# A change to a kernel

A Trainium2 kernel in raw Bass. Each change is traced through the code before it is run; then its result is given, and at the end why.

## The inputs

From the reference program:

~~~python
kernel_name = 'mk_decoder_postln_d1_seqx_r4_02fa18'
~~~

The reference program's inputs, by name, type and shape:

~~~text
x: float32 [32, 256, 256]
ctx_1024: float32 [32, 77, 256]
L0_attn_qkv_w: float32 [48, 256]
L0_attn_qkv_b: float32 [48]
L0_attn_proj_w: float32 [256, 256]
L0_attn_proj_b: float32 [256]
L0_ffn_bn_gamma: float32 [256]
L0_ffn_bn_beta: float32 [256]
L0_ffn_w_q: float32 [2048, 256]
L0_ffn_keys_p: float32 [8, 64, 2, 128]
L0_ffn_down: float32 [16384, 256]
L0_ffn_up: float32 [16384, 256]
~~~

## The kernel

This version passes the check below. Parts that the changes do not touch are left out, as marked.

~~~python
from contextlib import ExitStack
import concourse.bass as bass
from concourse import mybir
F32 = mybir.dt.float32
I32 = mybir.dt.int32
U32 = mybir.dt.uint32
ALU = mybir.AluOpType
ACT = mybir.ActivationFunctionType
AX = mybir.AxisListType
P = 128
BIG = 1e30
TINY = 1e-30
EPS = 1e-5
def decoder_layer(nc, x, xT, ctx_rows_d, ctx_cols_d, wqkvT_d, bqkv_d, projT_d, projb_d, gamma_d, beta_d, wq_d,
                  keysT_d, table_d, out_d):
    NB, S2, C = ctx_rows_d.shape
    T = x.shape[0] // NB
    NT = T // P
    CC = C // P
    HS = wqkvT_d.shape[1] // 3
    NHEAD = C // HS
    TILES = x.shape[0] // P
    KD, NPH, NK = keysT_d.shape
    NH = NPH // 2
    K = 8
    NE, W2 = table_d.shape
    NG = 4
    RG = (S2 + NG - 1) // NG
    RP = NG * RG
    W = T + 1
    SLOTS = 4
    assert NB == P // NG and C == T == 2 * P and W2 == 2 * C and NK == 64 and KD == P and NH == 2 * SLOTS
    ctx = ExitStack()
    with ctx:
        def sb(name, shape, dt=F32):
            return ctx.enter_context(nc.sbuf_tensor(name, shape, dt))
        def sem(name):
            return ctx.enter_context(nc.semaphore(name))
        x1_d = nc.dram_tensor("x1_scratch", (x.shape[0], C), F32, kind="Internal").ap()
        x2_d = nc.dram_tensor("x2_scratch", (x.shape[0], C), F32, kind="Internal").ap()
        dist_d = nc.dram_tensor("dist_scratch", (NB, RP * T), F32, kind="Internal").ap()
        bank = [ctx.enter_context(nc.psum_tensor(f"bank{i}", [P, 512], F32)) for i in range(8)]
        ident = sb("ident", [P, P])
        iota_i = sb("iota_i", [P, T], I32)
        iota = sb("iota", [P, T])
        iota8 = sb("iota8", [P, K])
        causal = sb("causal", [P, NT, P])
        ones = sb("ones", [P, RP])
        fold = sb("fold", [P, NB])
        wqk = sb("wqk", [P, CC, 48])
        wv = sb("wv", [P, CC, HS])
        bias_qk = sb("bias_qk", [48, 1])
        bias_v = sb("bias_v", [P, HS])
        proj = sb("proj", [HS + 1, C])
        gamma = sb("gamma", [P, CC])
        beta = sb("beta", [P, CC])
        keymap = sb("keymap", [P, CC, NPH * NK])
        ctx_rows = sb("ctx_rows", [RP, NB, C])
        ctx_norm = sb("ctx_norm", [RP, NB])
        bn = sb("bn", [P, CC, NB, 6])
        bn_mv = sb("bn_mv", [P, CC, 2])
        bn_scale = sb("bn_scale", [P, CC])
        bn_shift = sb("bn_shift", [P, CC])
        bn_tmp = sb("bn_tmp", [P, CC])
        eps_col = sb("eps_col", [P, 1])
        w_in = sem("w_in")
        wq_in = sem("wq_in")
        ctx_in = sem("ctx_in")
        consts = sem("consts")
        setup_v = sem("setup_v")
        keymap_mm = sem("keymap_mm")
        keymap_done = sem("keymap_done")
        x_in = [sem(f"x_in{i}") for i in range(2)]
        p_in = sem("p_in")
        xT_in = [sem(f"xT_in{i}") for i in range(2)]
        qkv_mm = sem("qkv_mm")
        qk_ready = sem("qk_ready")
        v_ready = sem("v_ready")
        wei_mm = sem("wei_mm")
        weid_ready = sem("weid_ready")
        weio_ready = sem("weio_ready")
        head_mm = sem("head_mm")
        head_ready = sem("head_ready")
        attn_mm = sem("attn_mm")
        sum_done = sem("sum_done")
        var_ready = sem("var_ready")
# ... lines 87 to 96 left out
        dist_out = [sem(f"dist_out{i}") for i in range(2)]
        cost_in = [sem(f"cost_in{g}") for g in range(NG)]
        table_init = sem("table_init")
        path_init = sem("path_init")
# ... lines 101 to 137 left out
        def rest(eng, spare):
            eng.sem_inc(spare, 1)
        def later(b, n):
            return not (isinstance(b, int) and b < n)
        def pipeline(eng, stages, peel, total=NB):
            def step(i, par):
                for stage, lag in stages:
                    if lag is None:
                        stage()
                        continue
                    b = i - lag
                    if not isinstance(b, int) or 0 <= b < total:
                        stage(b, (par + lag) % 2)
            for i in range(peel):
                step(i, i % 2)
            with eng.Fori(peel // 2, total // 2) as j:
                for par in range(2):
                    step(2 * j + par, par)
            for i in range(total, total + max(lag or 0 for _, lag in stages)):
                step(i, i % 2)
        def dmas(b, par):
            return 8 * (b - par) + 16
        with ExitStack() as st:
            def sa(name, shape, dt=F32):
                return st.enter_context(nc.sbuf_tensor(name, shape, dt))
            projT = sa("projT", [HS, C * NHEAD])
            ctx_cols = sa("ctx_cols", [P, CC, NB, S2])
            ctxm2 = sa("ctxm2", [P, 2, CC, RP])
            x_sb = sa("x_sb", [P, 2, NT, C])
            xT_sb = sa("xT_sb", [P, 2, CC, T])
            qT = sa("qT", [HS, 2, T])
            kT = sa("kT", [HS, 2, T])
            v_sb = sa("v_sb", [P, 2, NT, HS])
            weiT = sa("weiT", [P, 2, 3, P])
            headT = sa("headT", [HS + 1, 2, T])
            y1 = sa("y1", [P, 2, NT, C])
            st1 = sa("st1", [P, 2, NT, 6])
# ... lines 175 to 182 left out
            sq_scr = sa("sq_scr", [RP, 8, C])
            ps_qk, ps_v = bank[0][0:48, 0:T], bank[6][:, 0:NT * HS].rearrange("p (t d) -> p t d", t=NT)
            ps_wei = bank[1][:, 0:3 * P].rearrange("p (k t) -> p k t", k=3)
            ps_head = bank[2][0:HS, 0:T]
            ps_attn = bank[3][:, :].rearrange("p (t c) -> p t c", t=NT)
            ps_x1T = bank[4][:, :].rearrange("p (c t) -> p c t", c=CC)
            ps_dist = bank[5][0:RP, 0:T]
            block = st.enter_context(nc.Block())
            xb = x.rearrange("(b t p) c -> b p t c", b=NB, t=NT)
            x1b = x1_d.rearrange("(b t p) c -> b p t c", b=NB, t=NT)
            xTb = xT.rearrange("(k p) (b t) -> b p k t", k=CC, b=NB)
            @block.sync
            def _(sp):
                def one(ap, b):
                    return ap[bass.ds(b, 1)].rearrange("a p t c -> (a p) t c")
                def load_xT(b, par):
                    if isinstance(b, int) and b == 1:
                        for dst, src in ((projT[:, :], projT_d), (proj[HS:HS + 1, :], projb_d),
                                         (gamma[:, :], gamma_d), (beta[:, :], beta_d)):
                            sp.dma_start(dst, src).then_inc(p_in, 16)
                    if isinstance(b, int) and b == 2:
                        sp.wait_ge(consts, 6)
                        sp.dma_start(ctx_rows[0:S2, :, :], ctx_rows_d.rearrange("b s c -> s b c"))\
                            .then_inc(ctx_in, 16)
                        sp.dma_start(ctx_cols[:, :, :, :], ctx_cols_d.rearrange("(k p) b s -> p k b s", k=CC))\
                            .then_inc(ctx_in, 16)
                    if later(b, 2):
                        sp.wait_ge(qkv_mm, b - 1)
                    sp.dma_start(xT_sb[:, par], one(xTb, b)).then_inc(xT_in[par], 16)
                def load_x(b, par):
                    if later(b, 2):
                        sp.wait_ge(sum_done, b - 1)
                    sp.dma_start(x_sb[:, par], one(xb, b)).then_inc(x_in[par], 16)
                def store_x1(b, par):
                    sp.wait_ge(x1_ready, b + 1)
                    sp.dma_start(one(x1b, b), x1_sb[:, par]).then_inc(x1_out[par], 16)
                def store_dist(b, par):
                    sp.wait_ge(root_ready, b + 1)
                    sp.dma_start(dist_d[bass.ds(b, 1)].rearrange("a (i j) -> (a i) j", i=RP),
                                 dist_sb[:, par]).then_inc(dist_out[par], 16)
                for dst, src in ((wqk[:, :, 0:HS], wqkvT_d[:, 0:HS].rearrange("(k p) d -> p k d", k=CC)),
                                 (wqk[:, :, 32:32 + HS], wqkvT_d[:, HS:2 * HS].rearrange("(k p) d -> p k d", k=CC)),
                                 (wv[:, :, :], wqkvT_d[:, 2 * HS:].rearrange("(k p) d -> p k d", k=CC)),
                                 (bias_qk[0:HS, :], bqkv_d[0:HS]), (bias_qk[32:32 + HS, :], bqkv_d[HS:2 * HS]),
                                 (bias_v[:, :], bqkv_d[2 * HS:].rearrange("d a -> a d").to_broadcast([P, HS]))):
                    sp.dma_start(dst, src).then_inc(w_in, 16)
                pipeline(sp, [(load_xT, 0), (load_x, 5), (store_x1, 7), (store_dist, 11)], 14)
                for par in range(2):
                    sp.wait_ge(x1_out[par], 16 * NB // 2)
                    sp.wait_ge(dist_out[par], 16 * NB // 2)
            @block.gpsimd
            def _(pool):
                pool.memset(wqk[:, :, HS:32], 0.0)
                pool.memset(ones[:, :], 1.0)
                pool.memset(headT[:, :, :], 1.0)
                pool.memset(ctxm2[:, :, :, :], 0.0)
                pool.memset(eps_col[:, :], EPS)
                pool.memset(ident[:, :], 0.0)
                pool.memset(causal[:, :, :], 1.0)
                pool.iota(iota_i[:, :], [[1, T]], base=0, channel_multiplier=0)
                pool.drain()
                pool.affine_select(out=ident[:, :], in_=ident[:, :], compare_op=ALU.not_equal, fill=1.0, base=0,
                                   pattern=[[-1, P]], channel_multiplier=1)
                pool.affine_select(out=causal[:, :, :], in_=causal[:, :, :], compare_op=ALU.is_ge, fill=0.0,
                                   base=0, pattern=[[0, NT], [1, P]], channel_multiplier=-1)
                pool.drain()
                pool.memset(ctx_rows[64:RP, :, :], 0.0)
                pool.drain()
                pool.nop().then_inc(consts, 6)
                def squares(b, par):
                    pool.wait_ge(x1T_ready, b + 1)
                    pool.tensor_tensor(x1sq[:, :, :], x1T[:, par], x1T[:, par], ALU.mult)
                    pool.drain()
                    if later(b, 2):
                        pool.wait_ge(dist_mm, b - 1)
                    pool.tensor_tensor(x1sum[:, par, :], x1sq[:, 0, :], x1sq[:, 1, :], ALU.add).then_inc(sq_ready, 1)
                    pool.drain()
                pipeline(pool, [(squares, 0)], 2)
            @block.tensor
            def _(pe):
                def qkv(b, par):
                    pe.wait_ge(xT_in[par], dmas(b, par))
                    if later(b, 1):
                        pe.wait_ge(qk_ready, b)
                        pe.wait_ge(v_ready, b)
                    for c in range(CC):
                        pe.matmul(ps_qk, wqk[:, c, :], xT_sb[:, par, c, :], start=(c == 0), stop=(c == CC - 1))
                    for t in range(NT):
                        for c in range(CC):
                            mm = pe.matmul(ps_v[:, t, :], xT_sb[:, par, c, t * P:(t + 1) * P], wv[:, c, :],
                                           start=(c == 0), stop=(c == CC - 1))
                    mm.then_inc(qkv_mm, 1)
                def wei(b, par):
                    pe.wait_ge(qk_ready, b + 1)
                    if later(b, 1):
                        pe.wait_ge(weio_ready, b)
                    pe.matmul(ps_wei[:, 0, :], kT[:, par, P:T], qT[:, par, P:T], start=True, stop=True)
                    pe.matmul(ps_wei[:, 1:3, :].rearrange("p k t -> p (k t)"), kT[:, par, 0:P], qT[:, par, :],
                              start=True, stop=True).then_inc(wei_mm, 1)
                def head(b, par):
                    pe.wait_ge(v_ready, b + 1)
                    pe.wait_ge(weid_ready, b + 1)
                    pe.wait_ge(weio_ready, b + 1)
                    if later(b, 1):
                        pe.wait_ge(head_ready, b)
                    pe.matmul(ps_head, v_sb[:, par, 0, :], weiT[:, par, 1:3, :].rearrange("p k t -> p (k t)"),
                              start=True, stop=False)
                    pe.matmul(ps_head[:, P:T], v_sb[:, par, 1, :], weiT[:, par, 0, :], start=False, stop=True)\
                        .then_inc(head_mm, 1)
                def attn(b, par):
                    pe.wait_ge(head_ready, b + 1)
                    if later(b, 1):
                        pe.wait_ge(sum_done, b)
                    for t in range(NT):
                        mm = pe.matmul(ps_attn[:, t, :], headT[:, par, t * P:(t + 1) * P], proj[:, :],
                                       start=True, stop=True)
                    mm.then_inc(attn_mm, 1)
                def turn_x1(b, par):
                    pe.wait_ge(x1_ready, b + 1)
                    if later(b, 1):
                        pe.wait_ge(x1T_ready, b)
                    for c in range(CC):
                        for t in range(NT):
                            mm = pe.transpose(ps_x1T[:, c, t * P:(t + 1) * P], x1_sb[:, par, t, c * P:(c + 1) * P],
                                              ident[:, :])
                    mm.then_inc(x1T_mm, 1)
                def dist(b, par):
                    pe.wait_ge(ctxm2_ready, b + 1)
                    pe.wait_ge(x1T_ready, b + 1)
                    if later(b, 1):
                        pe.wait_ge(dist_ready, b)
                    for c in range(CC):
                        pe.matmul(ps_dist, ctxm2[:, par, c, :], x1T[:, par, c, :], start=(c == 0), stop=False)
                    pe.wait_ge(sq_ready, b + 1)
                    pe.matmul(ps_dist, ones[:, :], x1sum[:, par, :], start=False, stop=True).then_inc(dist_mm, 1)
                pe.wait_ge(consts, 6)
                pe.wait_ge(w_in, 16 * 6)
                pe.wait_ge(setup_v, 1)
                pipeline(pe, [(qkv, 0), (wei, 1), (head, 2), (attn, 3), (turn_x1, 6), (dist, 7)], 10)
            @block.scalar
            def _(act):
                def qk(b, par):
                    act.wait_ge(qkv_mm, b + 1)
                    if later(b, 2):
                        act.wait_ge(wei_mm, b - 1)
                    act.activation(qT[:, par, :], ps_qk[0:HS, :], ACT.Identity, bias=bias_qk[0:HS, :])
                    act.activation(kT[:, par, :], ps_qk[32:32 + HS, :], ACT.Identity, bias=bias_qk[32:32 + HS, :])\
                        .then_inc(qk_ready, 1)
                def wei_off(b, par):
                    act.wait_ge(weid_ready, b + 1)
                    act.wait_ge(wei_mm, b + 1)
                    if later(b, 2):
                        act.wait_ge(head_mm, b - 1)
                    act.activation(weiT[:, par, 2, :], ps_wei[:, 2, :], ACT.Copy).then_inc(weio_ready, 1)
                def x1_cols(b, par):
                    act.wait_ge(x1T_mm, b + 1)
                    if later(b, 2):
                        act.wait_ge(dist_mm, b - 1)
                        act.wait_ge(sq_ready, b - 1)
                    act.activation(x1T[:, par], ps_x1T[:, :, :], ACT.Copy).then_inc(x1T_ready, 1)
                def ctx_scale(b, par):
                    if not later(b, 1):
                        act.wait_ge(ctx_in, 32)
                    if later(b, 2):
                        act.wait_ge(dist_mm, b - 1)
                    rest(act, act_rests)
                    act.activation(ctxm2[:, par, :, 0:S2],
                                   ctx_cols[:, :, bass.ds(b, 1), :].rearrange("p k a s -> p k (a s)"),
                                   ACT.Copy, scale=-2.0).then_inc(ctxm2_ready, 1)
                def head(b, par):
                    act.wait_ge(head_mm, b + 1)
                    if later(b, 2):
                        act.wait_ge(attn_mm, b - 1)
                    act.activation(headT[0:HS, par, :], ps_head, ACT.Copy).then_inc(head_ready, 1)
                def std(b, par):
                    act.wait_ge(var_ready, b + 1)
                    act.activation(sd1[:, par, :], mv1[:, par, :, 1], ACT.Sqrt, bias=eps_col[:, :])\
                        .then_inc(std_ready, 1)
                def root(b, par):
                    act.wait_ge(dist_ready, b + 1)
                    act.activation(dist_sb[:, par, :], dist_sb[:, par, :], ACT.Sqrt).then_inc(root_ready, 1)
                act.wait_ge(consts, 6)
                act.wait_ge(w_in, 96)
                pipeline(act, [(qk, 0), (head, 2), (std, 4), (wei_off, 1), (ctx_scale, 6), (x1_cols, 6), (root, 9)], 12)
            @block.vector
            def _(dve):
                def v(b, par):
                    dve.wait_ge(qkv_mm, b + 1)
                    if later(b, 2):
                        dve.wait_ge(head_mm, b - 1)
                    dve.tensor_tensor(v_sb[:, par], ps_v, bias_v[:, None, :].to_broadcast([P, NT, HS]), ALU.add)\
                        .then_inc(v_ready, 1)
                def wei_diag(b, par):
                    dve.wait_ge(wei_mm, b + 1)
                    if later(b, 2):
                        dve.wait_ge(head_mm, b - 1)
                    dve.tensor_tensor(weiT[:, par, 0:2, :], ps_wei[:, 0:2, :], causal[:, :, :], ALU.mult)\
                        .then_inc(weid_ready, 1)
                def dist(b, par):
                    dve.wait_ge(dist_mm, b + 1)
                    if later(b, 2):
                        dve.wait_ge(dist_out[par], dmas(b, par) - 16)
                    dve.tensor_scalar(dist_sb[:, par, :], ps_dist, ctx_norm[:, bass.ds(b, 1)], TINY, ALU.add, ALU.max)\
                        .then_inc(dist_ready, 1)
                def residual(b, par):
                    dve.wait_ge(attn_mm, b + 1)
                    dve.wait_ge(x_in[par], dmas(b, par))
                    dve.tensor_tensor(y1[:, par], ps_attn, x_sb[:, par], ALU.add).then_inc(sum_done, 1)
                def recip(b, par):
                    dve.wait_ge(std_ready, b + 1)
                    dve.reciprocal(rs1[:, par, :], sd1[:, par, :])
                def settle():
                    dve.drain()
                def stats(b, par):
                    for t in range(NT):
                        dve.bn_stats(out=st1[:, par, t, :], in_=y1[:, par, t, :])
                def aggr(b, par):
                    for t in range(NT):
                        last = dve.bn_aggr(out=mv1[:, par, t, :], in_=st1[:, par, t, :])
                    last.then_inc(var_ready, 1)
                def scale(b, par):
                    if later(b, 2):
                        dve.wait_ge(x1_out[par], dmas(b, par) - 16)
                        dve.wait_ge(x1T_mm, b - 1)
                    for t in range(NT):
                        last = dve.tensor_scalar(x1_sb[:, par, t, :], y1[:, par, t, :], mv1[:, par, t, 0:1],
                                                 rs1[:, par, t:t + 1], ALU.subtract, ALU.mult)
                    last.then_inc(x1_ready, 1)
                def norms(b, par):
                    if not later(b, 1):
                        dve.wait_ge(ctx_in, 32)
                    if isinstance(b, int) and b < NB // 8:
                        for k in range(8 * b, 8 * b + 8):
                            dve.tensor_tensor_reduce(out=sq_scr[:, k % 8, :], in0=ctx_rows[:, k, :],
                                                     in1=ctx_rows[:, k, :], scale=1.0, scalar=0.0, op0=ALU.mult,
                                                     op1=ALU.add, accum_out=ctx_norm[:, k:k + 1])
                dve.wait_ge(consts, 6)
                dve.wait_ge(w_in, 96)
                dve.wait_ge(p_in, 64)
                dve.tensor_copy(iota[:, :], iota_i[:, :])
                dve.tensor_copy(iota8[:, :], iota_i[:, 0:K])
                dve.tensor_reduce(fold[:, :], ident[:, :].rearrange("p (g b) -> p b g", g=NG), AX.X, ALU.add)
                dve.tensor_reduce(proj[0:HS, :], projT[:, :].rearrange("d (c h) -> d c h", h=NHEAD), AX.X, ALU.add)\
                    .then_inc(setup_v, 1)
                pipeline(dve, [(residual, 4), (recip, 5), (dist, 8), (v, 0), (wei_diag, 1), (settle, None), (norms, 2),
                               (stats, 4), (scale, 5), (settle, None), (aggr, 4)], 10)
        with ExitStack() as st:
            def sw(name, shape, dt=F32):
                return st.enter_context(nc.sbuf_tensor(name, shape, dt))
            cost = sw("cost", [P, RG * T])
            acc = sw("acc", [P, (RG + 1) * W])
            best = sw("best", [P, RG * T])
            is_left = sw("is_left", [P, RG * T])
            entry = sw("entry", [P, RG * T])
            picked = sw("picked", [P, 2, T])
            path = sw("path", [P, RG + 1])
            lo_hi = sw("lo_hi", [P, 2, RP])
            bounds = sw("bounds", [RP, 2, NB])
            wq_rows = sw("wq_rows", [P, NPH, C])
            keysT = sw("keysT", [P, NPH, NK])
            above = sw("above", [S2, 2, T])
            mask = sw("mask", [S2, 2, T])
            x1_sb = sw("x1_again", [P, 2, NT, C])
            y2 = sw("y2", [P, 2, NT, C])
# ... lines 447 to 451 left out
            x2_sb = sw("x2_sb", [P, 2, NT, C])
            ps_bounds = bank[0][0:RP, 0:2 * NB].rearrange("p (a b) -> p a b", a=2)
            ps_warp = [bank[1 + i][:, :].rearrange("p (t c) -> p t c", t=NT) for i in range(2)]
            ps_x2T = [bank[3 + i][:, :].rearrange("p (c t) -> p c t", c=CC) for i in range(2)]
            ps_key = [bank[4 + i] for i in range(4)]
            x1b = x1_d.rearrange("(b t p) c -> b p t c", b=NB, t=NT)
            x2b = x2_d.rearrange("(b t p) c -> b p t c", b=NB, t=NT)
            acc3 = acc[:, :].rearrange("p (r w) -> p r w", w=W)
            block = st.enter_context(nc.Block())
            @block.sync
            def _(sp):
                for g in range(NG):
                    sp.dma_start(cost[NB * g:NB * (g + 1), :], dist_d[:, RG * T * g:RG * T * (g + 1)])\
                        .then_inc(cost_in[g], 16)
                sp.dma_start(keysT[:, :, :], keysT_d).then_inc(wq_in, 16)
                sp.dma_start(wq_rows[:, :, :], wq_d.rearrange("(g d) c -> d g c", g=NPH)).then_inc(wq_in, 16)
                def one(ap, b):
                    return ap[bass.ds(b, 1)].rearrange("a p t c -> (a p) t c")
                def load(b, par):
                    if later(b, 2):
                        sp.wait_ge(sum2_done, b - 1)
                    sp.dma_start(x1_sb[:, par], one(x1b, b)).then_inc(x1_in[par], 16)
                def store(b, par):
                    sp.wait_ge(x2_ready, b + 1)
                    sp.dma_start(one(x2b, b), x2_sb[:, par]).then_inc(x2_out[par], 16)
                pipeline(sp, [(load, 0), (store, 5)], 6)
                for par in range(2):
                    sp.wait_ge(x2_out[par], 16 * NB // 2)
            @block.gpsimd
            def _(pool):
                pool.memset(acc[:, :], BIG)
                pool.drain()
                pool.memset(acc[0:NB, 0:1], 0.0)
                pool.memset(best[:, :], BIG)
                pool.memset(lo_hi[:, :, :], 0.0)
                pool.memset(path[:, :], 0.0)
                pool.drain()
                pool.nop().then_inc(table_init, 1)
            @block.scalar
            def _(act):
                act.wait_ge(keymap_mm, 1)
                for i in range(4):
                    kc = act.activation(keymap[:, i // 2, (i % 2) * 512:(i % 2 + 1) * 512], ps_key[i][:, :], ACT.Copy)
                kc.then_inc(keymap_done, 1)
                act.wait_ge(bounds_mm, 1)
                act.activation(bounds[:, :, :], ps_bounds, ACT.Copy).then_inc(bounds_ready, 1)
                def std(b, par):
                    act.wait_ge(var2_ready, b + 1)
                    act.activation(sd2[:, par, :], mv2[:, par, :, 1], ACT.Sqrt, bias=eps_col[:, :])\
                        .then_inc(std2_ready, 1)
                def norm(b, par):
                    act.wait_ge(shift2_ready, b + 1)
                    if later(b, 2):
                        act.wait_ge(x2_out[par], dmas(b, par) - 16)
                        act.wait_ge(x2T_mm, b - 1)
                    for t in range(NT):
                        last = act.activation(x2_sb[:, par, t, :], y2[:, par, t, :], ACT.Identity,
                                              scale=rs2[:, par, t:t + 1], bias=nb2[:, par, t:t + 1])
                    last.then_inc(x2_ready, 1)
                pipeline(act, [(norm, 3), (std, 2)], 6)
                act.wait_ge(bnvar_ready, 1)
                act.activation(bn_tmp[:, :], bn_mv[:, :, 1], ACT.Sqrt, bias=eps_col[:, :]).then_inc(bnstd_ready, 1)
            @block.tensor
            def _(pe):
                pe.wait_ge(wq_in, 32)
                for c in range(CC):
                    for g in range(NPH):
                        mm = pe.matmul(ps_key[2 * c + g // NH][:, (g % NH) * NK:(g % NH + 1) * NK],
                                       wq_rows[:, g, c * P:(c + 1) * P], keysT[:, g, :], start=True, stop=True)
                mm.then_inc(keymap_mm, 1)
                pe.wait_ge(path_done, 1)
                for a in range(2):
                    mm = pe.matmul(ps_bounds[:, a, :], lo_hi[:, a, :], fold[:, :], start=True, stop=True)
                mm.then_inc(bounds_mm, 1)
                def warp(b, par):
                    pe.wait_ge(mask_ready, b + 1)
                    if later(b, 2):
                        pe.wait_ge(sum2_done, b - 1)
                    for t in range(NT):
                        mm = pe.matmul(ps_warp[par][:, t, :], mask[:, par, t * P:(t + 1) * P],
                                       ctx_rows[0:S2, bass.ds(b, 1), :].rearrange("s a c -> s (a c)"),
                                       start=True, stop=True)
                    mm.then_inc(warp_mm, 1)
                def turn(b, par):
                    pe.wait_ge(x2_ready, b + 1)
                    if later(b, 2):
                        pe.wait_ge(bn_done, b - 1)
                    for c in range(CC):
                        for t in range(NT):
                            mm = pe.transpose(ps_x2T[par][:, c, t * P:(t + 1) * P],
                                              x2_sb[:, par, t, c * P:(c + 1) * P], ident[:, :])
                    mm.then_inc(x2T_mm, 1)
                pe.wait_ge(keymap_done, 1)
                pipeline(pe, [(turn, 4), (warp, 1)], 6)
            @block.vector
            def _(dve):
                dve.wait_ge(table_init, 1)
                for g in range(NG):
                    q = slice(NB * g, NB * (g + 1))
                    rows = min(RG, S2 - RG * g)
                    dve.wait_ge(cost_in[g], 16)
                    if g:
                        dve.tensor_copy(acc[q, 0:W], acc[NB * (g - 1):NB * g, RG * W:(RG + 1) * W])
                        dve.drain()
                    def row(r):
                        dve.tensor_tensor(best[q, bass.ds(r * T, T)], acc[q, bass.ds(r * W + 1, T)],
                                          acc[q, bass.ds(r * W, T)], ALU.min)
                        dve.drain()
                        dve.tensor_tensor_scan(acc[q, bass.ds(r * W + W + 1, T)], best[q, bass.ds(r * T, T)],
                                               cost[q, bass.ds(r * T, T)], BIG, ALU.min, ALU.add)
                        dve.drain()
                    U = 10
# ... lines 564 to 575 left out
                dve.scalar_tensor_tensor(out=best3, in0=entry3, scalar=-0.75,
                                         in1=iota[:, None, :].to_broadcast([P, RG, T]), op0=ALU.mult, op1=ALU.add)
                dve.drain()
                dve.scalar_tensor_tensor(out=best[:, :], in0=is_left[:, :], scalar=-1.0, in1=best[:, :],
                                         op0=ALU.add, op1=ALU.mult)
                dve.drain()
                dve.tensor_tensor_scan(entry[:, :], is_left[:, :], best[:, :], 0.0, ALU.mult, ALU.subtract)
# ... lines 583 to 585 left out
                def climb(q, r, par):
                    dve.scalar_tensor_tensor(out=picked[q, par, :], in0=iota[q, :], scalar=path[q, bass.ds(r + 1, 1)],
                                             in1=best[q, bass.ds(r * T, T)], op0=ALU.is_le, op1=ALU.mult,
                                             accum_out=path[q, bass.ds(r, 1)])
                    dve.drain()
                for g in range(NG - 1, -1, -1):
                    q, rows = slice(NB * g, NB * (g + 1)), min(RG, S2 - RG * g)
                    if g == NG - 1:
                        dve.memset(path[q, rows:rows + 1], float(T - 1))
                    else:
                        dve.tensor_copy(path[q, RG:RG + 1], path[NB * (g + 1):NB * (g + 2), 0:1])
                    dve.drain()
                    U = 10
# ... lines 599 to 602 left out
                    for r in range(rows - 1 - (rows // U * U if rows // U > 1 else 0), -1, -1):
                        climb(q, r, r % 2)
                for g in range(NG):
                    q, rows = slice(NB * g, NB * (g + 1)), min(RG, S2 - RG * g)
                    for a in range(2):
                        dve.tensor_copy(lo_hi[q, a, RG * g:RG * g + rows], path[q, a:a + rows])
# ... lines 609 to 611 left out
                def masks_above(b, par):
                    dve.tensor_scalar(above[:, par, :], iota[0:S2, :], bounds[0:S2, 0, bass.ds(b, 1)], None, ALU.is_ge)
                def masks(b, par):
                    if later(b, 2):
                        dve.wait_ge(warp_mm, b - 1)
                    dve.scalar_tensor_tensor(out=mask[:, par, :], in0=iota[0:S2, :],
                                             scalar=bounds[0:S2, 1, bass.ds(b, 1)], in1=above[:, par, :],
                                             op0=ALU.is_le, op1=ALU.mult).then_inc(mask_ready, 1)
                def add(b, par):
                    dve.wait_ge(warp_mm, b + 1)
                    dve.wait_ge(x1_in[par], dmas(b, par))
                    if later(b, 2):
                        dve.wait_ge(x2_ready, b - 1)
                    dve.tensor_tensor(y2[:, par], ps_warp[par], x1_sb[:, par], ALU.add).then_inc(sum2_done, 1)
                def stats(b, par):
                    for t in range(NT):
                        dve.bn_stats(out=st2[:, par, t, :], in_=y2[:, par, t, :])
                def aggr(b, par):
                    for t in range(NT):
                        last = dve.bn_aggr(out=mv2[:, par, t, :], in_=st2[:, par, t, :])
                    last.then_inc(var2_ready, 1)
                def recip(b, par):
                    dve.wait_ge(std2_ready, b + 1)
                    dve.reciprocal(rs2[:, par, :], sd2[:, par, :])
                def shift(b, par):
                    dve.scalar_tensor_tensor(out=nb2[:, par, :], in0=mv2[:, par, :, 0], scalar=-1.0,
                                             in1=rs2[:, par, :], op0=ALU.mult, op1=ALU.mult)\
                        .then_inc(shift2_ready, 1)
                def chan_stats(b, par):
                    dve.wait_ge(x2T_mm, b + 1)
                    for c in range(CC):
                        last = dve.bn_stats(out=bn[:, c, bass.ds(b, 1), :].rearrange("p a s -> p (a s)"),
                                            in_=ps_x2T[par][:, c, :])
                    last.then_inc(bn_done, 1)
                def settle():
                    dve.drain()
                pipeline(dve, [(masks_above, 0), (add, 2), (recip, 3), (settle, None), (masks, 0), (shift, 3), (chan_stats, 5),
                               (stats, 2), (settle, None), (aggr, 2)], 8)
                dve.drain()
                for c in range(CC):
# ... lines 652 to 661 left out
        with ExitStack() as st:
            def se(name, shape, dt=F32):
                return st.enter_context(nc.sbuf_tensor(name, shape, dt))
            HK = NH * K
# ... lines 666 to 694 left out
            ROUTE_AT = 3
            def tiles(eng, step):
                for n in range(2):
                    step(n, n)
                with eng.Fori(1, TILES // 2 - 1) as j:
                    for par in range(2):
                        step(2 * j + par, par)
                for n in range(TILES - 2, TILES):
                    step(n, n % 2)
            block = st.enter_context(nc.Block())
            @block.sync
            def _(sp):
                def load(n, par):
                    if not (isinstance(n, int) and n < 2):
                        sp.wait_ge(sum3_done, n - 1)
                        sp.wait_ge(xT_mm, n - 1)
                        sp.wait_ge(x2c_ready, n - 1)
                    sp.dma_start(x2_sb[:, par], x2t[bass.ds(n, 1)].rearrange("a p c -> (a p) c"))\
                        .then_inc(x2_in[par], 16)
                def store(n, par):
                    sp.wait_ge(y_ready, n + 1)
                    sp.dma_start(outt[bass.ds(n, 1)].rearrange("a p c -> (a p) c"), yo[:, par])\
                        .then_inc(y_out[par], 16)
                load(0, 0)
                def step(n, par):
                    if not (isinstance(n, int) and n < 1):
                        pass
                    if not (isinstance(n, int) and n == TILES - 1):
                        load(n + 1, 1 - par)
                    if not (isinstance(n, int) and n < 1):
                        store(n - 1, 1 - par)
                tiles(sp, step)
                store(TILES - 1, 1)
                for par in range(2):
                    sp.wait_ge(y_out[par], 16 * TILES // 2)
            @block.gpsimd
            def _(pool):
                def step(n, par):
                    pool.wait_ge(idx_ready, n + 1)
                    for h in range(NH):
                        if not (isinstance(n, int) and n * NH + h < SLOTS):
                            pool.wait_ge(chunk_done, n * NH + (h + 1 - SLOTS))
                        rest(pool, pool_rests)
                        for k in range(K):
                            e = h * K + k
                            pool.indirect_dma_start(
                                out=rows[:, h % SLOTS, k, :], out_offset=None, in_=table_d,
                                in_offset=bass.IndirectOffsetOnAxis(ap=idx[:, par, e:e + 1], axis=0),
                            ).then_inc(gathered[h % SLOTS], 16)
                tiles(pool, step)
            @block.tensor
            def _(pe):
                def route(n, par):
                    pe.wait_ge(x2_in[par], 8 * (n - par) + 16)
                    if not (isinstance(n, int) and n < 1):
                        pe.wait_ge(xn_ready, n)
                    for c in range(CC):
                        mm = pe.transpose(ps_xT[:, c, :], x2_sb[:, par, c * P:(c + 1) * P], ident[:, :])
                    mm.then_inc(xT_mm, 1)
                    pe.wait_ge(xn_ready, n + 1)
                    if not (isinstance(n, int) and n < 1):
                        pe.wait_ge(scores_read, n)
                    for s in range(2):
                        for c in range(CC):
                            mm = pe.matmul(ps_score[s][:, :], xnT[:, c, :], keymap[:, c, s * 512:(s + 1) * 512],
                                           start=(c == 0), stop=(c == CC - 1))
                    mm.then_inc(score_mm, 1)
                def step(n, par):
                    for h in range(NH):
                        if h == 1 and not (isinstance(n, int) and n == TILES - 1):
                            route(n + 1, 1 - par)
                        pe.wait_ge(diag_ready, n * NH + (h + 1))
                        if h == 0 and not (isinstance(n, int) and n < 2):
                            pe.wait_ge(sum3_done, n - 1)
                        for k in range(K):
                            mm = pe.matmul(ps_out[par], diag[:, h % 2, k, :], rows[:, h % SLOTS, k, C:W2],
                                           start=(h == 0 and k == 0), stop=(h == NH - 1 and k == K - 1))
                        mm.then_inc(chunk_done, 1)
                route(0, 0)
                tiles(pe, step)
            @block.scalar
            def _(act):
                def route(n, par):
                    act.wait_ge(x2_in[par], 8 * (n - par) + 16)
                    if not (isinstance(n, int) and n < 2):
                        act.wait_ge(hid_ready, NH * (n - 1))
                    act.activation(ps_x2[par], x2_sb[:, par], ACT.Copy).then_inc(x2c_ready, 1)
                    act.wait_ge(xT_mm, n + 1)
                    if not (isinstance(n, int) and n < 1):
                        act.wait_ge(score_mm, n)
                    for c in range(CC):
                        last = act.activation(xnT[:, c, :], ps_xT[:, c, :], ACT.Identity, scale=bn_scale[:, c:c + 1],
                                              bias=bn_shift[:, c:c + 1])
                    last.then_inc(xn_ready, 1)
                def gates(n, par):
                    act.wait_ge(idx_ready, n + 1)
                    if not (isinstance(n, int) and n < 2):
                        act.wait_ge(coef_ready, NH * (n - 1))
                    act.activation(gate[:, par, :], sel[:, :, :].rearrange("p h k -> p (h k)"), ACT.Sigmoid)\
                        .then_inc(gate_ready, 1)
                def gelu(n, par, h):
                    act.wait_ge(hid_ready, n * NH + (h + 1))
                    act.activation(gel[:, par, h * K:(h + 1) * K], hid[:, par, h * K:(h + 1) * K], ACT.Gelu)\
                        .then_inc(gelu_ready, 1)
                def diags(n, par, h):
                    act.wait_ge(coef_ready, n * NH + (h + 1))
                    if not (isinstance(n, int) and n * NH + h < 2):
                        act.wait_ge(chunk_done, n * NH + (h - 1))
                    for k in range(K):
                        last = act.activation(diag[:, h % 2, k, :], ident[:, :], ACT.Copy,
                                              scale=coef[:, par, h * K + k:h * K + k + 1])
                    last.then_inc(diag_ready, 1)
                def std(n, par):
                    act.wait_ge(var3_ready, n + 1)
                    act.activation(sd3[:, :], mv3[:, 1:2], ACT.Sqrt, bias=eps_col[:, :]).then_inc(std3_ready, 1)
                act.wait_ge(norm_ready, 1)
                route(0, 0)
                gates(0, 0)
                def step(n, par):
                    more = not (isinstance(n, int) and n == TILES - 1)
                    for h in range(NH):
                        gelu(n, par, h)
                        diags(n, par, h)
                        if h == 1:
                            if not (isinstance(n, int) and n < 1):
                                std(n - 1, 1 - par)
                            if more:
                                route(n + 1, 1 - par)
                        if h == ROUTE_AT and more:
                            gates(n + 1, 1 - par)
                tiles(act, step)
                std(TILES - 1, 1)
            @block.vector
            def _(dve):
                def route(n, par):
# ... lines 830 to 833 left out
                    def score(p, h):
                        return ps_score[p][:, h * NK:(h + 1) * NK]
# ... lines 836 to 868 left out
                    dve.scalar_tensor_tensor(out=idx[:, par, :], in0=half_key[:, 0, :], scalar=float(NK),
                                             in1=half_key[:, 1, :], op0=ALU.mult, op1=ALU.add).then_inc(idx_ready, 1)
                def hidden(n, par, h):
                    dve.wait_ge(gathered[h % SLOTS], n * (2 * 16 * K) + 16 * K * (h // SLOTS + 1))
                    for k in range(K):
                        last = dve.tensor_tensor_reduce(
                            out=rows[:, h % SLOTS, k, 0:C], in0=rows[:, h % SLOTS, k, 0:C], in1=ps_x2[par], scale=1.0, scalar=0.0,
                            op0=ALU.mult, op1=ALU.add, accum_out=hid[:, par, h * K + k:h * K + k + 1])
                    last.then_inc(hid_ready, 1)
                def coefs(n, par, h):
                    dve.wait_ge(gelu_ready, n * NH + (h + 1))
                    s = slice(h * K, (h + 1) * K)
                    dve.tensor_tensor(coef[:, par, s], gel[:, par, s], gate[:, par, s], ALU.mult)\
                        .then_inc(coef_ready, 1)
                def norm(n, par):
                    dve.wait_ge(chunk_done, NH * (n + 1))
                    dve.tensor_tensor(y3[:, :], ps_out[par], x2_sb[:, par], ALU.add).then_inc(sum3_done, 1)
                    dve.drain()
                    dve.bn_stats(out=st3[:, :], in_=y3[:, :])
                    dve.drain()
                    dve.bn_aggr(out=mv3[:, :], in_=st3[:, :]).then_inc(var3_ready, 1)
                def scale(n, par):
                    dve.wait_ge(std3_ready, n + 1)
                    dve.reciprocal(rs3[:, :], sd3[:, :])
                    dve.drain()
                    if not (isinstance(n, int) and n < 2):
                        dve.wait_ge(y_out[par], 8 * (n - par))
                    dve.tensor_scalar(yo[:, par, :], y3[:, :], mv3[:, 0:1], rs3[:, :], ALU.subtract, ALU.mult)\
                        .then_inc(y_ready, 1)
# ... lines 898 to 915 left out
def kernel(x, ctx_1024, L0_attn_qkv_w, L0_attn_qkv_b, L0_attn_proj_w, L0_attn_proj_b, L0_ffn_bn_gamma,
# ... lines 917 to 921 left out
    B, T, C = x.shape
# ... lines 923 to 944 left out
    for name, v in ins.items():
        arrays[f"in_{name}"] = v
        args.append(nc.dram_tensor(f"in_{name}", v.shape, mybir.dt.from_np(v.dtype), kind="ExternalInput").ap())
    args.append(nc.dram_tensor("out_y", (B * T, C), mybir.dt.float32, kind="ExternalOutput").ap())
# ... lines 949 to 952 left out
~~~

## The check

Each version is built for the chip and then run in the instruction-level simulator with its race detector on. The run must end, and the outputs must be finite and agree with the reference within bounds. A version can fail by a data race, a semaphore race, a deadlock, NaN or inf, wrong values, a read of memory that it has not written, or a refusal by the build. The simulator fills memory that was never written with NaN and refuses most reads of bytes that still belong to an earlier tile.

## Change 1, to the kernel above

~~~diff
--- before.py
+++ after.py
@@ -200,12 +200,14 @@
                         for dst, src in ((projT[:, :], projT_d), (proj[HS:HS + 1, :], projb_d),
                                          (gamma[:, :], gamma_d), (beta[:, :], beta_d)):
                             sp.dma_start(dst, src).then_inc(p_in, 16)
-                    if isinstance(b, int) and b == 2:
-                        sp.wait_ge(consts, 6)
-                        sp.dma_start(ctx_rows[0:S2, :, :], ctx_rows_d.rearrange("b s c -> s b c"))\
+                    if isinstance(b, int) and 2 <= b < 2 + NB // 8:
+                        if b == 2:
+                            sp.wait_ge(consts, 6)
+                        some = slice(8 * (b - 2), 8 * (b - 1))
+                        sp.dma_start(ctx_rows[0:S2, some, :], ctx_rows_d[some].rearrange("b s c -> s b c"))\
                             .then_inc(ctx_in, 16)
-                        sp.dma_start(ctx_cols[:, :, :, :], ctx_cols_d.rearrange("(k p) b s -> p k b s", k=CC))\
-                            .then_inc(ctx_in, 16)
+                        sp.dma_start(ctx_cols[:, :, some, :],
+                                     ctx_cols_d[:, some].rearrange("(k p) b s -> p k b s", k=CC)).then_inc(ctx_in, 16)
                     if later(b, 2):
                         sp.wait_ge(qkv_mm, b - 1)
                     sp.dma_start(xT_sb[:, par], one(xTb, b)).then_inc(xT_in[par], 16)
@@ -226,7 +228,7 @@
                                  (bias_qk[0:HS, :], bqkv_d[0:HS]), (bias_qk[32:32 + HS, :], bqkv_d[HS:2 * HS]),
                                  (bias_v[:, :], bqkv_d[2 * HS:].rearrange("d a -> a d").to_broadcast([P, HS]))):
                     sp.dma_start(dst, src).then_inc(w_in, 16)
-                pipeline(sp, [(load_xT, 0), (load_x, 5), (store_x1, 7), (store_dist, 11)], 14)
+                pipeline(sp, [(load_xT, 0), (load_x, 5), (store_x1, 7), (store_dist, 10)], 12)
                 for par in range(2):
                     sp.wait_ge(x1_out[par], 16 * NB // 2)
                     sp.wait_ge(dist_out[par], 16 * NB // 2)
@@ -342,7 +344,7 @@
                     act.activation(x1T[:, par], ps_x1T[:, :, :], ACT.Copy).then_inc(x1T_ready, 1)
                 def ctx_scale(b, par):
                     if not later(b, 1):
-                        act.wait_ge(ctx_in, 32)
+                        act.wait_ge(ctx_in, 4 * NB)
                     if later(b, 2):
                         act.wait_ge(dist_mm, b - 1)
                     rest(act, act_rests)
@@ -363,7 +365,7 @@
                     act.activation(dist_sb[:, par, :], dist_sb[:, par, :], ACT.Sqrt).then_inc(root_ready, 1)
                 act.wait_ge(consts, 6)
                 act.wait_ge(w_in, 96)
-                pipeline(act, [(qk, 0), (head, 2), (std, 4), (wei_off, 1), (ctx_scale, 6), (x1_cols, 6), (root, 9)], 12)
+                pipeline(act, [(root, 9), (qk, 0), (head, 2), (std, 4), (wei_off, 1), (ctx_scale, 6), (x1_cols, 6)], 12)
             @block.vector
             def _(dve):
                 def v(b, par):
@@ -409,9 +411,8 @@
                                                  rs1[:, par, t:t + 1], ALU.subtract, ALU.mult)
                     last.then_inc(x1_ready, 1)
                 def norms(b, par):
-                    if not later(b, 1):
-                        dve.wait_ge(ctx_in, 32)
                     if isinstance(b, int) and b < NB // 8:
+                        dve.wait_ge(ctx_in, 32 * (b + 1))
                         for k in range(8 * b, 8 * b + 8):
                             dve.tensor_tensor_reduce(out=sq_scr[:, k % 8, :], in0=ctx_rows[:, k, :],
                                                      in1=ctx_rows[:, k, :], scale=1.0, scalar=0.0, op0=ALU.mult,
@@ -424,8 +425,8 @@
                 dve.tensor_reduce(fold[:, :], ident[:, :].rearrange("p (g b) -> p b g", g=NG), AX.X, ALU.add)
                 dve.tensor_reduce(proj[0:HS, :], projT[:, :].rearrange("d (c h) -> d c h", h=NHEAD), AX.X, ALU.add)\
                     .then_inc(setup_v, 1)
-                pipeline(dve, [(residual, 4), (recip, 5), (dist, 8), (v, 0), (wei_diag, 1), (settle, None), (norms, 2),
-                               (stats, 4), (scale, 5), (settle, None), (aggr, 4)], 10)
+                pipeline(dve, [(residual, 4), (recip, 5), (v, 0), (wei_diag, 1), (settle, None), (norms, 4),
+                               (stats, 4), (dist, 8), (scale, 5), (settle, None), (aggr, 4)], 10)
         with ExitStack() as st:
             def sw(name, shape, dt=F32):
                 return st.enter_context(nc.sbuf_tensor(name, shape, dt))
@@ -474,7 +475,7 @@
                 def store(b, par):
                     sp.wait_ge(x2_ready, b + 1)
                     sp.dma_start(one(x2b, b), x2_sb[:, par]).then_inc(x2_out[par], 16)
-                pipeline(sp, [(load, 0), (store, 5)], 6)
+                pipeline(sp, [(load, 0), (store, 3)], 6)
                 for par in range(2):
                     sp.wait_ge(x2_out[par], 16 * NB // 2)
             @block.gpsimd
~~~

### Trace

1. Hunks, with NB = P // NG = 32 and NB // 8 = 4.
- SP `load_xT`: the context load is split into four chunks of 8 batches, issued at b = 2, 3, 4, 5. Each chunk has two DMAs, into `ctx_rows[0:S2, some, :]` and `ctx_cols[:, :, some, :]`, both on `ctx_in` (+16 each).
- SP pipeline, block 1: `store_dist` lag 11 → 10, peel 14 → 12. Touches `root_ready`, `dist_out`, `dist_sb`.
- ACT `ctx_scale`: the wait on `ctx_in` goes from 32 to `4 * NB` = 128.
- ACT pipeline: `root` (lag 9) moves to the front.
- DVE `norms`: the wait becomes `ctx_in >= 32 * (b + 1)` for b = 0..3.
- DVE pipeline: `norms` lag 2 → 4; `dist` (lag 8) moves behind `stats`. Touches `ctx_norm`, `ps_dist` (bank 5), `dist_sb`.
- SP pipeline, block 2: `store` lag 5 → 3. Touches `x2_ready`, `sum2_done`, `x2_out`.

2. Chunk shapes. The slices are b=2: 0:8, b=3: 8:16, b=4: 16:24, b=5: 24:32, so all 32 batches are covered. b stays a Python int for i < 12, so all four chunks are emitted. `ctx_rows_d[some]` has shape (8, S2, C) and rearranges to (S2, 8, C), matching the destination. The indexing `ctx_cols[:, :, some, :]` matches "p k b s" with b = 8. The memset `ctx_rows[64:RP, :, :]` precedes `consts` = 6, which SP waits on before chunk 0, and the later chunks are issued after that wait. Total on `ctx_in`: 8 × 16 = 128.

3. ACT wait. `act.wait_ge(ctx_in, 4 * NB)` is 128, the full count of all eight DMAs, so only one set of increments meets it. ACT reaches it at step 6. Chunk 3 is issued at SP step 5, after `load_xT(4)` waited on `qkv_mm >= 3`. That needs `qk_ready` 2 from ACT step 1 and `v_ready` 2 from DVE step 1. No cycle runs through this wait.

4. DVE waits: 32 (step 4), 64 (step 5), 96 (step 6), 128 (step 7). Does `ctx_in >= 32` mean chunk 0 has landed? The SP instruction order is:
- b=2: chunk 0 rows, chunk 0 cols, `wait_ge(qkv_mm, 1)`, xT(2).
- b=3: chunk 1 rows, chunk 1 cols, `wait_ge(qkv_mm, 2)`, xT(3).
- b=4: chunk 2, `wait_ge(qkv_mm, 3)`, xT(4).
- b=5: chunk 3.

SP never waits on `ctx_in` between chunks. The `qkv_mm` waits depend on xT loads, `w_in`, `setup_v` and `qk_ready`/`v_ready`, none of which follows a `ctx_in` wait at these trips: DVE `v(1)` is at step 1, and the first `norms` is at step 4.

5. Is there an indirect order? `qkv(b)` waits on `xT_in[par]`, the completion of a later DMA on the same queue: xT(2) is issued after chunk 0. Chunk 1 is issued right after xT(2) with no wait on it, so chunk 1 is unordered against chunk 0's completion in any case. The Trainium skill, "DMA: Bandwidth & Descriptors", states that completion is not FIFO per issuing engine. It also states that when two DMAs in flight share a semaphore, the later one's early engine completions can fill a partial count before the earlier one has landed.

6. How many increments can be pending when DVE waits for 32? DVE has by then run `v(4)` in the same step, which waited on `qkv_mm >= 5`. That needs xT(4) loaded, and xT(4) is issued after chunks 0, 1 and 2. So at least six DMAs on `ctx_in` have been issued. The value 32 can be made of chunk 0 cols plus chunk 1 rows, or of partial counts from several DMAs. The read `in0=ctx_rows[:, k, :]` for k = 0..7 comes right behind this wait. The waits for 64 and 96 are partial counts too; only the last wait, 128, is the full count. The passing version waited for 32 with exactly two DMAs, the full total. This is a wait that different increments can meet. The ambiguity is already set up when chunk 1 is issued at SP step 3 with chunk 0 unconfirmed.

7. `norms` against `dist`. `norms(3)` writes `ctx_norm[:, 24:32]` at step 7, and the peel of 10 keeps b an int. `dist(0)` reads `ctx_norm` at step 8, after the `settle` drains of steps 7 and 8. `sq_scr` is rewritten once per step with drains in between. Closed by `(settle, None)`.

8. `dist`, `root` and `store_dist`. DVE `dist(b)` runs at step b+8 and waits on `dist_out[par] >= dmas - 16`, the store of b-2. That store is at SP step b+8 and waits on `root_ready >= b-1`. `root(b-2)` is at the front of ACT step b+7 and needs DVE `dist(b-2)` from step b+6.
- Before `store_dist` in SP step i come `load_xT(i)` (needs `qkv_mm >= i-1`, PE step i-2), `load_x(i-5)` (needs `sum_done >= i-6`, DVE step i-3) and `store_x1(i-7)` (needs DVE `scale` at step i-2). All are earlier than DVE step i.
- ACT step i now starts with `root(i-9)`, which needs DVE step i-1's `dist`. That needs `dist_mm` from the end of PE step i-2, and SP step i-1.
- Earlier in DVE step i-1, `recip(i-6)` needs `std` from ACT step i-2, and `v(i-1)` needs `qkv(i-1)`, which needs `qk_ready` from ACT step i-2. `wei_diag(i-2)` needs `wei(i-2)` at PE step i-1, which needs ACT steps i-2 only. `residual(i-5)` needs PE step i-2.

No stage needs ACT step i, so there is no cycle. Peel 12 exceeds lag 10, so b ≥ 2 inside the loop. Bank 5 reuse is still guarded by `pe.wait_ge(dist_ready, b)`, at PE step b+7 against DVE step b+7. DVE at that step needs only PE stages issued before `dist`.

9. Block 2, `store` at lag 3. SP step i runs `load(i)` (needs `sum2_done >= i-1`, that is `add(i-2)` at DVE step i), then `store(i-3)` (needs `norm(i-3)` at ACT step i, which needs `shift(i-3)` at DVE step i).
- `shift` follows `add(i-2)`, which needs `load(i-2)`, already issued, and `x2_ready >= i-3` from ACT step i-1.
- `norm(i-3)` also needs store(i-5), at SP step i-2, and `turn(i-5)` at PE step i-1.
- `load(i+1)` follows, first needed at DVE step i+3.

The chain holds without a cycle, and buffer reuse is still guarded by the unchanged waits.

10. Weighing. The reorderings in steps 7 to 9 close. The remaining fault is the set of partial waits on `ctx_in` in `norms`. Eight DMAs share one semaphore with no wait on `ctx_in` between them, and 32, 64 and 96 are intermediate values. The ambiguous wait comes before the read of `ctx_rows` behind it and exists on every schedule. The forecast is a semaphore race on `ctx_in`.

Verdict before the run: it fails with a semaphore race (chance of passing: 7 in 100).

### Result

The version failed with a semaphore race.

~~~text
SemaphoreRace: DVE (I-1144) waits for semaphore $102 ctx_in >= 32, which can be met by SP (I-65) (incremented it to 16), SP (I-66) (incremented it to 32) and also by SP (I-77) (incremented it to 112), SP (I-78) (incremented it to 128): on hardware the wait may pass after either.
~~~

## Trying a fix

Step 6 found it: DVE (I-1144) is the wait for 32 in `norms(0)`; I-65 and I-66 are chunk 0, I-77 and I-78 chunk 3. SP must issue each chunk only after the previous one's full count, which mends 64 and 96 too, with no further semaphores.

~~~diff
--- before.py
+++ after.py
@@ -204,4 +204,6 @@
                         if b == 2:
                             sp.wait_ge(consts, 6)
+                        else:
+                            sp.wait_ge(ctx_in, 32 * (b - 2))
                         some = slice(8 * (b - 2), 8 * (b - 1))
                         sp.dma_start(ctx_rows[0:S2, some, :], ctx_rows_d[some].rearrange("b s c -> s b c"))\
~~~

SP waits for 32, 64 and 96 before chunks 1, 2 and 3, so every increment beyond a DVE count comes after the increments that count needs. Each SP wait needs only DMAs already issued, so no cycle arises, and the total stays 128 for `ctx_scale`. The waits can hold back `xT` loads, which affects no order of buffers. The moved `root`, `dist` and `store` stages could still hide a second fault, though their guards recount correctly. Chance of passing: 90 in 100.

The patched version passed the check.

The run confirms that SP's waits for 32, 64 and 96 end the semaphore race; the patched version was not run on a chip. It cures the fault but adds more order than needed: chunks no longer overlap, and SP holds later loads and stores behind each of the first three chunks. "SP must issue each chunk only after the previous one's full count" is too strong, since one semaphore per chunk would also do. The reordered stages were not tested alone.

## Why change 1 failed

The deciding rule is in the Trainium skill, "DMA: Bandwidth & Descriptors": DMAs in flight on one semaphore can fill a partial count for each other. Before the change `dve.wait_ge(ctx_in, 32)` was safe because exactly two DMAs incremented `ctx_in`, so 32 was the full count. The pattern can harm a chip: that page reports stale reads observed on trn2 in one test program. The run here does not show whether this kernel would read stale rows.

The trace in hindsight. Steps 4 to 6 decided it, and what they say of the counts holds. So does the bound in step 6, "at least six DMAs", since `v(4)` needs xT(4), issued after three chunks. The result bears out step 10: the ambiguous wait is reported, not the read of `ctx_rows` behind it. The trace named no second fault, and the run of the patched version, which keeps the reorderings of steps 7 to 9, showed none.

To carry over. When one load is split into several DMAs and a consumer waits for one part, check every increment that a wait does not count: it must be ordered after that wait, or after all the increments that the wait counts. A partial count on a shared semaphore does not say which DMA landed, so give each part its own semaphore, or issue the next part only after the full count so far has arrived or after the consumer has passed its wait.
